# A change to a kernel

A Trainium2 kernel in raw Bass. Each change is traced through the code before it is run; then its result is given, and at the end why.

## The inputs

The reference program's inputs, by name, type and shape:

~~~text
x: float32 [32, 32, 256]
ctx_512: float32 [32, 257, 128]
L0_xattn_Wq: float32 [256, 256]
L0_xattn_bq: float32 [256]
L0_xattn_Wk: float32 [128, 256]
L0_xattn_bk: float32 [256]
L0_xattn_Wv: float32 [128, 256]
L0_xattn_bv: float32 [256]
L0_xattn_Wo: float32 [256, 256]
L0_xattn_bo: float32 [256]
L0_attn_gain: float32 []
L0_attn_w_q: float32 [256, 256]
L0_attn_w_k: float32 [256, 256]
L0_attn_w_v: float32 [256, 256]
L0_attn_w_o: float32 [256, 256]
L0_ffn_gate_w: float32 [8, 256]
L0_ffn_beta: float32 [8]
L0_ffn_gate_proj_w: float32 [8, 256, 512]
L0_ffn_up_proj_w: float32 [8, 256, 512]
L0_ffn_down_proj_w: float32 [8, 512, 256]
L0_ffn_shared_gate_w: float32 [1, 256, 512]
L0_ffn_shared_up_w: float32 [1, 256, 512]
L0_ffn_shared_down_w: float32 [1, 512, 256]
~~~

## The kernel

This version passes the check below. Parts that the changes do not touch are left out, as marked.

~~~python
import concourse.bass as bass
from concourse import mybir
from contextlib import ExitStack
F32 = mybir.dt.float32
F32R = mybir.dt.float32r
F16 = mybir.dt.float16
I32 = mybir.dt.int32
U32 = mybir.dt.uint32
ALU = mybir.AluOpType
ACT = mybir.ActivationFunctionType
AX = mybir.AxisListType
B, S, E = 32, 32, 256
LK, C = 257, 128
H, D = 16, 16
NE, M = 8, 512
P = 128
TOK = B * S
NT = TOK // P
SPT = P // S
G = 4
UW = 65
VP = 66
WW = 264
WD = WW + 16
TILES = (2 * TOK + NE * (P - 1)) // P
LN_EPS = 1e-5
MP_EPS = 1e-4
MP_MIX = 0.5 / (0.5 ** 2 + 0.5 ** 2) ** 0.5
ATT_SHIFT = -20.0
EARLY = 6
SPANS = ((0, 4), (4, 6), (6, 8))
SPANS3 = ((0, 2), (2, 6), (6, 8))
FAR = 16384.0
RW = E + 8
NR = 7
NV = 6
W4T = 3
def perceiver_kernel(nc, a, out, xs_dram, u_dram):
    ctx = ExitStack()
    with ctx:
        def sb(name, shape, dt=F32, stack=ctx):
            return stack.enter_context(nc.sbuf_tensor(name, shape, dt))
        def sem(name):
            return ctx.enter_context(nc.semaphore(name))
        quad = ctx.enter_context(nc.psum_tensor("quad", [P, 4, 512], F32))
        bank = [quad[:, i, :] for i in range(4)] + [ctx.enter_context(nc.psum_tensor(f"bank{i}", [P, 512], F32)) for i in range(4, 8)]
# ... lines 47 to 75 left out
        xnT = sb("xnT", [P, 2, TOK], F32, st)
        x = sb("x", [P, NT, E], F32, st)
        xrows = sb("xrows", [P, NT, RW], F32, st)
# ... lines 79 to 111 left out
        sc = ExitStack()
        wdn = sb("wdn", [P, NE, 4, E], F32, sc)
# ... lines 114 to 116 left out
        xh = [sb(f"xh{i}", [P, 2, P], F32R, sc) for i in range(2)]
        xl = [sb(f"xl{i}", [P, 2, P], F32R, sc) for i in range(2)]
# ... lines 119 to 121 left out
        yrow = [sb(f"yrow{i}", [P, E], F32, sc) for i in range(2)]
# ... lines 123 to 131 left out
        before = sb("before", [P, NE, NT + 1], F32, sc)
# ... lines 133 to 138 left out
        tend = sb("tend", [P, NE + 1], F32, sc)
        cmpj = sb("cmpj", [P, 24, NE], F32, sc)
        te_f = sb("te_f", [P, 24], F32, sc)
        te_i = sb("te_i", [P, 24], I32, sc)
        sl_f = sb("sl_f", [P, 2, NT], F32, sc)
        sl_i = sb("sl_i", [P, 2, NT], I32, sc)
        sb("spacer", [P, 640], F32, sc)
        wgu = sb("wgu", [P, NE, 2, 2, M], F32, sc)
        sdn = sb("sdn", [P, 4, E], F32, sc)
        sg_only = ExitStack()
        sgu = sb("sgu", [P, 2, 2, M], F32, sg_only)
        sg_only.close()
        wl1 = sb("wl1", [P, 2, 2, M], F32R, sc)
        sc.close()
        st.close()
        sr = ExitStack()
        wh = [sb(f"wh{i}", [P, 2, 2, M], F32R, sr) for i in range(2)]
        sb("spacer2", [P, NT, E], F32, sr)
        wl = [sb("wl0", [P, 2, 2, M], F32R, sr), wl1]
        sr.close()
        def s_(names):
            return [sem(n) for n in names.split()]
# ... lines 161 to 181 left out
        qn_ok, SB_ps, exb, far_ok, OB_ps, oc_out, OT_ps, o_out, W2_ps, x3_ok = s_("qn_ok SB_ps exb far_ok OB_ps oc_out OT_ps o_out W2_ps x3_ok")
        LG_ps, lg_out, LGT_ps, both_ok, RK_ps, gl_ok, ge_ok, te_ok, slot_ok, scat = s_("LG_ps lg_out LGT_ps both_ok RK_ps gl_ok ge_ok te_ok slot_ok scat")
        row_in = s_("row_in0 row_in1 row_in2 row_in3 row_in4 row_in5 row_in6")
        g_hit, g_sel, added, info_ok = s_("g_hit g_sel added info_ok")
        XT_ps, xt_out, G_ps, GU_ps, silu_ok, hid_ok, HT_ps, ht_out, Y_ps, y_out = s_("XT_ps xt_out G_ps GU_ps silu_ok hid_ok HT_ps ht_out Y_ps y_out")
        stored = sem("stored")
        wh_g, wh_u, wl_g, wl_u, xh_ok, yr_out = s_("wh_g wh_u wl_g wl_u xh_ok yr_out")
        N_BIAS = 3
        x_rows = a["x"].rearrange("b s e -> (b s) e").rearrange("(t p) e -> p t e", p=P)
        out_rows = out[0:TOK, :].rearrange("(t p) e -> p t e", p=P)
        def diag(t):
            return wide[t % 2][:, :].rearrange("p (h c) -> p h c", h=4)[:, :, 0:4 * UW].rearrange("p h (g c) -> p g h c", c=UW)[:, :, :, 0:D]
        def sums(t):
            rows = wide[t % 2][:, 0:4 * WW].rearrange("p (h c) -> p h c", h=4)
            return rows[:, :, 0:4 * UW].rearrange("p h (g c) -> p g h c", c=UW)[:, :, :, UW - 1], rows[:, :, 4 * UW:WW].rearrange("p h g -> p g h")
        def wait(eng, s, v):
            if not isinstance(v, int) or v > 0:
                eng.wait_ge(s, v)
        def heads(v):
            return v.rearrange("p (h d) -> p h d", d=D)
        def pair(p):
            return slice(2 * p * P, (2 * p + 2) * P)
        def qk_bank(t):
            return bank[(0, 1, 2, 0, 5, 6, 7, 7)[t]]
        def vt_bank(p):
            return bank[(3, 3, 7, 6)[p]]
        def w2_bank(t):
            return bank[(7, 6, 7, 6, 7, 7, 6, 7)[t]]
        def ob_bank(t):
            return bank[5 - t % 2]
        def n3_bank(p):
            return bank[(6, 2, 3, 6)[p]]
        def n2_bank(p):
            return bank[6]
        def oc(t):
            return acc[:, 2 * (t % 4):2 * (t % 4) + 2, :].rearrange("p a e -> p (a e)")
        with nc.Block() as block:
            @block.sync
            def _(sp):
                def context(g):
                    sp.dma_start(cT[g % 2][:, :, :], a["ctxT"][g]).then_inc(ld_c[g % 2], 16)
# ... lines 223 to 235 left out
                def turn(n):
                    wait(sp, U_ps, n - 2)
                    for h in range(2):
                        sp.wait_ge(p_los, 2 * n + h + 1)
                        sp.dma_start(pT[n % 3][:, h, :, :], p16[n % 2][:, h, :, :, :].rearrange("p a g k -> p (a g k)"),
                                     transpose=True).then_inc(turned[n % 3], 16)
                def attended(t):
                    for j in range(4):
                        sp.wait_ge(un_out[j], 16 * (t + 1))
                    wait(sp, cat_ok, t - 1)
                    sp.dma_start(wide[t % 2][:, 0:4 * WW], u_dram[t].rearrange("(r h) c -> r (h c)", h=4)).then_inc(wide_in[t % 2], 16)
                turn(0)
# ... lines 248 to 260 left out
                sp.wait_ge(WO_ps, NT)
                sp.dma_start(sgu[:, 0, :, :], a["L0_ffn_shared_gate_w"].rearrange("a (k p) m -> p (a k) m", p=P)).then_inc(ld_s, 16)
                sp.dma_start(sgu[:, 1, :, :], a["L0_ffn_shared_up_w"].rearrange("a (k p) m -> p (a k) m", p=P)).then_inc(ld_s, 16)
                sp.dma_start(sdn[:, :, :], a["L0_ffn_shared_down_w"].rearrange("a (k p) n -> p (a k) n", p=P)).then_inc(ld_s, 16)
                sp.wait_ge(pool_k, 3)
                sp.dma_start(xs_dram.rearrange("(j p) e -> p j e", p=P),
                             pad_row[:, :].rearrange("p (a e) -> p a e", a=1).to_broadcast([P, TILES, RW])).then_inc(xs_pad, 16)
                for e in range(NE):
                    sp.dma_start(wgu[:, e, 0, :, :], a["L0_ffn_gate_proj_w"][e].rearrange("(k p) m -> p k m", p=P)).then_inc(ld_e, 16)
                    sp.dma_start(wgu[:, e, 1, :, :], a["L0_ffn_up_proj_w"][e].rearrange("(k p) m -> p k m", p=P)).then_inc(ld_e, 16)
                sp.wait_ge(W2_ps, NT)
                for e in range(NE):
                    sp.dma_start(wdn[:, e, :, :], a["L0_ffn_down_proj_w"][e].rearrange("(k p) n -> p k n", p=P)).then_inc(ld_d, 16)
                def rows_in(n):
                    sp.dma_start(xrow[n % NR][:, :], xs_dram[n * P:(n + 1) * P, :]).then_inc(row_in[n % NR], 16)
                for t in range(NT):
                    sp.wait_ge(y_out, t + 1)
                    sp.dma_start(out_rows[:, t, :], acc[:, t, :]).then_inc(stored, 16)
                    if t == NT // 2:
                        sp.wait_ge(scat, 16 * 2 * NT)
                        for n in range(NR):
                            rows_in(n)
                for n in range(NR, TILES):
                    sp.wait_ge(XT_ps, n - NR + 1)
                    sp.wait_ge(g_hit, n - NR + 1)
                    sp.wait_ge(added, 16 * (n - NR + 1))
                    rows_in(n)
                sp.wait_ge(added, 16 * TILES)
                sp.wait_ge(stored, 16 * NT)
            @block.gpsimd
            def _(pool):
                links = [0]
                def link(ins):
                    links[0] += 1
                    ins.then_inc(pool_c, 1)
                    pool.wait_ge(pool_c, links[0])
# ... lines 297 to 303 left out
                link(pool.affine_select(out=head_mask[:, :, :], in_=head_mask[:, :, :], compare_op=ALU.is_ge, fill=0.0,
                                        base=15, pattern=[[16, 8], [0, 16]], channel_multiplier=-1))
                pool.tensor_tensor(out=mask4[:, :], in0=head_mask[:, 0:4, 0], in1=head_mask[:, 4:8, 0], op=ALU.add).then_inc(mask_ok, 1)
                for i in range(NV):
                    for v, one in ((v_hi, 1.0), (v_lo, 0.0)):
# ... lines 309 to 318 left out
                link(pool.memset(xrows[:, :, E:RW], 0.0))
                pool.iota(xrows[:, :, E:E + 1].bitcast(I32), pattern=[[P, NT], [0, 1]], base=0, channel_multiplier=1).then_inc(pool_k, 1)
                link(pool.memset(pad_row[:, :], 0.0))
                pool.iota(pad_row[:, E:E + 1].bitcast(I32), pattern=[[1, 1]], base=TOK, channel_multiplier=1).then_inc(pool_k, 1)
                def split(n, h):
                    h2 = slice(2 * h, 2 * h + 2)
                    pool.wait_ge(exps, 4 * n + 2 * h + 2)
                    if h == 0 and n >= 2:
                        pool.wait_ge(turned[(n - 2) % 3], 32 * ((n - 2) // 3 + 1))
                    pool.tensor_scalar(out=p16[n % 2][:, h, 0, :, :], in0=prob[n % 4][:, h2, 0:256], scalar1=1.0, scalar2=0.0,
                                       op0=ALU.mult, op1=ALU.add).then_inc(p_his, 1)
                    pool.wait_ge(p_his, 2 * n + h + 1)
                    pool.tensor_tensor(out=p16[n % 2][:, h, 1, :, :], in0=prob[n % 4][:, h2, 0:256], in1=p16[n % 2][:, h, 0, :, :],
                                       op=ALU.subtract).then_inc(p_los, 1)
                def bias(t):
                    pool.wait_ge(ln_rows, t + 1)
                    pool.tensor_tensor(out=x[:, t, :], in0=x[:, t, :], in1=bo_f[:, :], op=ALU.add).then_inc(res_bias, 1)
# ... lines 336 to 347 left out
                for n in range(B):
                    t, j = divmod(n, 4)
                    split(n, 0)
                    split(n, 1)
                    wait(pool, un_out[j], 16 * t)
                    pool.tensor_copy(un[j][:, 4 * UW:WW], prob[n % 4][:, :, 256:257].rearrange("p g a -> p (g a)")).then_inc(p_last, 1)
                    if n == 3:
# ... lines 355 to 373 left out
                for t in range(NT):
                    for r in range(2):
                        pool.indirect_dma_start(xs_dram, bass.IndirectOffsetOnAxis(ap=sl_i[:, r, t:t + 1], axis=0),
                                                xrows[:, t, :], None).then_inc(scat, 16)
                pool.wait_ge(stored, 16 * NT)
                for n in range(TILES):
                    pool.wait_ge(yr_out, n + 1)
                    wait(pool, added, 16 * n)
                    pool.indirect_dma_start(out, bass.IndirectOffsetOnAxis(ap=xrow[n % NR][:, E:E + 1].bitcast(I32), axis=0),
                                            yrow[n % 2][:, :], None, compute_op=ALU.add).then_inc(added, 16)
            @block.scalar
            def _(act):
                def copy(o, i):
                    return act.activation(o, i, ACT.Copy)
                def deviation(done, signal, i, span):
                    tiles = slice(*span)
                    act.wait_ge(done, i + 1)
                    act.activation(ln_rs[:, tiles], ln_mv[:, tiles, 1], ACT.Sqrt, bias=eps_ln[:, 0:1]).then_inc(signal, 1)
                def n2_out_(p):
                    act.wait_ge(N2_ps, p + 1)
                    copy(xnT[:, :, pair(p)], n2_bank(p)[:, :].rearrange("p (k n) -> p k n", k=2)).then_inc(n2_out, 1)
                def n3_out_(p):
                    act.wait_ge(N3_ps, p + 1)
                    copy(xnT[:, :, pair(p)], n3_bank(p)[:, :].rearrange("p (k n) -> p k n", k=2)).then_inc(n3_out, 1)
                def qk_out_(t):
                    act.wait_ge(QK_ps, t + 1)
                    wait(act, ss_ok, t - 1)
                    act.activation(sq[t % 2][:, :], qk_bank(t)[:, :], ACT.Square).then_inc(sq_ok, 1)
                    copy(qk[:, t, :], qk_bank(t)[:, :]).then_inc(qk_out, 1)
                def vt_out_(p):
                    act.wait_ge(VT_ps, p + 1)
                    copy(vT[:, :, 8 * p:8 * p + 8, 0:S], vt_bank(p)[:, :].rearrange("p (h b s) -> p h b s", h=2, b=8)).then_inc(vt_out, 1)
                def oc_(t):
                    act.wait_ge(OB_ps, t + 1)
                    wait(act, OT_ps, t - 3)
                    copy(oc(t), ob_bank(t)[:, :]).then_inc(oc_out, 1)
                def table(kind, i):
                    act.activation(spare[:, i:i + 1], eps_ln[:, :], kind)
                def root(g):
                    tiles = slice(*SPANS[g])
                    act.wait_ge(ss_ok, SPANS[g][1])
                    act.activation(rn[:, tiles, :], ss[:, tiles, :], ACT.Sqrt).then_inc(rt_ok, 1)
                def weights_(t):
                    act.wait_ge(SB_ps, t + 1)
                    if t == 0:
                        act.wait_ge(p_los, 2 * B)
                        act.wait_ge(p_last, B)
                    elif t >= 4:
                        act.wait_ge(OB_ps, t - 3)
                    act.activation(prob[t % 4][:, :, 0:256], quad[:, :, 0:256], ACT.Exp, bias=shift_c[:, 0:1]).then_inc(exb, 1)
                def first_norm(i, tiles):
                    act.wait_ge(ln1_stat, i + 1)
                    act.activation(ln_rs[:, tiles], ln_mv[:, tiles, 1], ACT.Sqrt, bias=eps_ln[:, 0:1]).then_inc(ln1_dev, 1)
                def k_out(m, f):
                    act.wait_ge((K0_ps, K1_ps)[f], m + 1)
                    wait(act, S_ps, 2 * (m - 3) + f + 1)
                    act.activation(kT[m % 3][:, f, :], bank[6 + f][:, 0:LK], ACT.Identity, bias=bqkv[:, 1, f:f + 1]).then_inc((k0_out, k1_out)[f], 1)
                def v_hi_(m):
                    act.wait_ge(V_ps, m + 1)
                    wait(act, U_ps, m - NV + 1)
                    copy(v_hi[m % NV][:, :, :, 0:64].rearrange("p t g d -> p (t g) d"), bank[5][:, :].rearrange("p (n d) -> p n d", d=64)).then_inc(v_his, 1)
                def lnt_out_(t):
                    act.wait_ge(LNT_ps, t + 1)
                    copy(xnT[:, :, t * P:(t + 1) * P], bank[4][:, 0:2 * P].rearrange("p (k n) -> p k n", k=2)).then_inc(lnt_out, 1)
                def cc_out_(t):
                    act.wait_ge(CC_ps, t + 1)
                    copy(ccT[t % 2][:, :, :], bank[4][:, 0:2 * P].rearrange("p (k n) -> p k n", k=2)).then_inc(cc_out, 1)
                def exp_(m, h):
                    act.wait_ge(mx, 2 * m + h + 1)
                    if h == 0:
                        wait(act, p_los, 2 * (m - 3))
                        wait(act, p_last, m - 3)
                    for g in (2 * h, 2 * h + 1):
                        act.activation(prob[m % 4][:, g, :], quad[:, g, 0:LK], ACT.Exp, bias=negmax[m % 4][:, g:g + 1]).then_inc(exps, 1)
                def u_out_(n):
                    act.wait_ge(U_ps, n + 1)
                    wait(act, un_out[n % 4], 16 * (n // 4))
                    copy(un[n % 4][:, 0:4 * UW], bank[7][:, 0:4 * UW]).then_inc(u_out, 1)
# ... lines 452 to 475 left out
                for n in range(B - 3):
# ... lines 477 to 501 left out
                    if t in (W4T, W4T + 1) and j < 2:
                        i = 2 * (t - W4T) + j
                        act.wait_ge(w4_ps, i + 1)
                        copy(w4T[:, i % 2, 2 * (i // 2):2 * (i // 2) + 2, :], bank[4][:, :].rearrange("p (w o) -> p w o", w=2)).then_inc(w4_ok, 1)
                    if n == B - 5:
                        n2_out_(0)
# ... lines 508 to 532 left out
                root(1)
                weights_(3)
                oc_(2)
                n2_out_(3)
                weights_(4)
                oc_(3)
                weights_(5)
                qk_out_(6)
                table(ACT.Sqrt, 1)
                qk_out_(7)
                root(2)
                deviation(n3_stat, n3_dev, 0, SPANS3[0])
                table(ACT.Exp, 2)
                vt_out_(3)
# ... lines 547 to 558 left out
                def silu(q):
                    s = q % 2
                    act.wait_ge(G_ps, q + 1)
                    wait(act, hid_ok, q - 1)
                    act.activation(sg[s][:, :], bank[2 * s][:, :], ACT.Silu).then_inc(silu_ok, 1)
                def hidden(q):
                    act.wait_ge(HT_ps, q + 1)
                    wait(act, Y_ps, q - 1)
                    copy(hT[q % 2][:, :, :], bank[5][:, :].rearrange("p (k n) -> p k n", k=4)).then_inc(ht_out, 1)
                def high(k):
                    e = act.value_load(te_i[0:1, k:k + 1], min_val=0, max_val=NE - 1)
                    if k > 0:
                        act.wait_ge(GU_ps, NT + k - 1)
                    for n in range(2):
                        copy(wh[k % 2][:, n, :, :], wgu[:, bass.ds(e, 1), n, :, :].rearrange("p a k m -> p (a k) m")).then_inc((wh_g, wh_u)[n], 1)
                def y_(q):
                    s = q % 2
                    k = q - NT
                    act.wait_ge(Y_ps, q + 1)
                    wait(act, added, 16 * (k - 1))
                    act.wait_ge(g_sel, k + 1)
                    act.activation(yrow[s][:, :], bank[6 + s][:, 0:E], ACT.Copy, scale=gsel[k % NR][:, 0:1]).then_inc(yr_out, 1)
                silu(0)
                n3_out_(3)
                silu(1)
                act.wait_ge(LG_ps, 1)
                copy(acc[:, 0, :], bank[4][:, 0:E]).then_inc(lg_out, 1)
                hidden(0)
                silu(2)
                table(ACT.Exp, 6)
                act.wait_ge(gl_ok, 1)
                act.activation(gate[:, :, :], gate[:, :, :], ACT.Exp, scale=-1.0).then_inc(ge_ok, 1)
                hidden(1)
                table(ACT.Silu, 7)
                for q in range(2, NT - 1):
                    silu(q + 1)
                    hidden(q)
                    if q == NT - 3:
                        act.wait_ge(te_ok, 1)
                        act.wait_ge(ld_e, 16 * 2 * NE)
                        high(0)
                for q in range(NT - 1, NT + TILES):
                    if q + 2 < NT + TILES:
                        high(q + 2 - NT)
                    if q > NT:
                        y_(q - 1)
                    if q + 1 < NT + TILES:
                        silu(q + 1)
                    hidden(q)
                y_(NT + TILES - 1)
            @block.vector
            def _(dve):
                links = [0]
                def link(ins):
                    links[0] += 1
                    ins.then_inc(dve_c, 1)
                    dve.wait_ge(dve_c, links[0])
                def tt(o, i0, i1, op):
                    return dve.tensor_tensor(out=o, in0=i0, in1=i1, op=op)
                def first_stats(tiles):
                    for t in tiles:
                        last = dve.bn_stats(ln_st[:, t, :], x[:, t, :])
                    link(last)
                    for t in tiles:
                        last = dve.bn_aggr(ln_mv[:, t, :], ln_st[:, t, :])
                    last.then_inc(ln1_stat, 1)
                def first_norm(i, span):
                    dve.wait_ge(ln1_dev, i + 1)
                    link(dve.reciprocal(ln_rs[:, span], ln_rs[:, span]))
                def masked_q(t):
                    dve.wait_ge(Q_ps, t + 1)
                    wait(dve, S_ps, 8 * (t - 1))
                    for f in range(2):
                        dve.scalar_tensor_tensor(out=qm[t % 2][:, f, :, :, :].rearrange("p b q h -> p (b q) h"),
                                                 in0=bank[4][:, f * P:(f + 1) * P].rearrange("p (q a) -> p q a", a=1).to_broadcast([P, P, 4]),
                                                 scalar=bqkv[:, 0, f:f + 1],
                                                 in1=mask4[:, :].rearrange("p (a h) -> p a h", a=1).to_broadcast([P, P, 4]),
                                                 op0=ALU.add, op1=ALU.mult).then_inc(qm_ok, 1)
                def v_lo_(m):
                    dve.wait_ge(v_his, m + 1)
                    tt(v_lo[m % NV][:, :, :, 0:64].rearrange("p t g d -> p (t g) d"), bank[5][:, :].rearrange("p (n d) -> p n d", d=64),
                       v_hi[m % NV][:, :, :, 0:64].rearrange("p t g d -> p (t g) d"), ALU.subtract).then_inc(v_los, 1)
                def max_(m, h):
                    dve.wait_ge(S_ps, 2 * m + h + 1)
                    dve.tensor_reduce(negmax[m % 4][:, 2 * h:2 * h + 2], quad[:, 2 * h:2 * h + 2, 0:LK], axis=AX.X, op=ALU.max,
                                      negate=True).then_inc(mx, 1)
                def sums_(t):
                    dve.wait_ge(wide_in[t % 2], 16 * (t // 2 + 1))
                    total, plast = sums(t)
                    link(tt(den[t % 2][:, :, :], total, plast, ALU.add))
                    dve.reciprocal(den[t % 2][:, :, :], den[t % 2][:, :, :]).then_inc(den_ok, 1)
                def last_key(t):
                    dve.wait_ge(VL_ps, t + 1)
                    tt(cat[t % 2][:, :].rearrange("p (g h d) -> p g h d", g=G, h=4), bank[4][:, 0:E].rearrange("p (g h d) -> p g h d", g=G, h=4),
                       sums(t)[1].rearrange("p g (h a) -> p g h a", a=1).to_broadcast([P, G, 4, D]), ALU.mult).then_inc(vl_out, 1)
                def cat_(t):
                    c4 = cat[t % 2][:, :].rearrange("p (g h d) -> p g h d", g=G, h=4)
                    dve.wait_ge(vl_out, t + 1)
                    dve.wait_ge(den_ok, t + 1)
                    link(tt(c4, c4, diag(t), ALU.add))
                    tt(c4, c4, den[t % 2][:, :, :].rearrange("p g (h a) -> p g h a", a=1).to_broadcast([P, G, 4, D]), ALU.mult).then_inc(cat_ok, 1)
                def x2_(t):
                    dve.wait_ge(WO_ps, t + 1)
                    dve.wait_ge(res_bias, t + 1)
                    tt(x[:, t, :], x[:, t, :], bank[4][:, 0:E], ALU.add).then_inc(x2_ok, 1)
                def x2_stats(t):
                    dve.wait_ge(x2_ok, t + 1)
                    dve.bn_stats(ln_st[:, t, :], x[:, t, :]).then_inc(x2_st, 1)
                def first_rows(t):
                    dve.tensor_scalar(out=xn[:, t, :], in0=x[:, t, :], scalar1=ln_mv[:, t, 0:1], scalar2=ln_rs[:, t:t + 1],
                                      op0=ALU.subtract, op1=ALU.mult).then_inc(ln_rows, 1)
                def gather(span, signal):
                    for t in range(*span):
                        last = dve.bn_aggr(ln_mv[:, t, :], ln_st[:, t, :])
                    last.then_inc(signal, 1)
                def invert(i, signal, span):
                    tiles = slice(*span)
                    dve.wait_ge(signal, i + 1)
                    link(dve.reciprocal(ln_rs[:, tiles], ln_rs[:, tiles]))
                def norm_rows(t, signal):
                    dve.tensor_scalar(out=xn[:, t, :], in0=x[:, t, :], scalar1=ln_mv[:, t, 0:1], scalar2=ln_rs[:, t:t + 1],
                                      op0=ALU.subtract, op1=ALU.mult).then_inc(signal, 1)
                def ss_(t):
                    dve.wait_ge(sq_ok, t + 1)
                    dve.tensor_reduce(ss[:, t, :], sq[t % 2][:, :].rearrange("p (h d) -> p h d", d=D), axis=AX.X, op=ALU.add).then_inc(ss_ok, 1)
                def scales(g):
                    tiles = slice(*SPANS[g])
                    r = rn[:, tiles, :]
                    dve.wait_ge(rt_ok, g + 1)
                    link(dve.tensor_scalar(out=r, in0=r, scalar1=D ** -0.5, scalar2=MP_EPS, op0=ALU.mult, op1=ALU.add))
                    link(dve.reciprocal(r, r))
                    link(dve.scalar_tensor_tensor(out=rw[:, tiles, :], in0=r[:, :, 0:H], scalar=S ** -0.5, in1=r[:, :, H:2 * H],
                                                  op0=ALU.mult, op1=ALU.mult))
                def qn_(t):
                    dve.wait_ge(qk_out, t + 1)
                    tt(heads(qk[:, t, 0:E]), heads(qk[:, t, 0:E]), rw[:, t, :].rearrange("p (h a) -> p h a", a=1).to_broadcast([P, H, D]),
                       ALU.mult).then_inc(qn_ok, 1)
                def o_(t):
                    dve.wait_ge(OT_ps, t + 1)
                    link(dve.reciprocal(rden[t % 2][:, :], ob_bank(t)[:, E:E + 8]))
                    tt(oT[:, :, t * P:(t + 1) * P].rearrange("p h (b s) -> p h b s", b=4),
                       ob_bank(t)[:, 0:E].rearrange("p (h b s) -> p h b s", h=2, b=4),
                       rden[t % 2][:, :].rearrange("p (h b a) -> p h b a", h=2, a=1).to_broadcast([P, 2, 4, S]), ALU.mult).then_inc(o_out, 1)
                def x3_(t):
                    dve.wait_ge(W2_ps, t + 1)
                    link(tt(xn[:, t, :], xn[:, t, :], w2_bank(t)[:, 0:E], ALU.add))
                    dve.scalar_tensor_tensor(out=x[:, t, :], in0=xn[:, t, :], scalar=MP_MIX, in1=x[:, t, :], op0=ALU.mult,
                                             op1=ALU.add).then_inc(x3_ok, 1)
                def x3_stats(t):
                    dve.wait_ge(x3_ok, t + 1)
                    last = dve.bn_stats(ln_st[:, t, :], x[:, t, :])
                    if t in (1, 5, 7):
                        link(last)
                def up(q):
                    s = q % 2
                    dve.wait_ge(silu_ok, q + 1)
                    dve.wait_ge(GU_ps, q + 1)
                    wait(dve, HT_ps, q - 1)
                    tt(hid[s][:, :], sg[s][:, :], bank[2 * s + 1][:, :], ALU.mult).then_inc(hid_ok, 1)
                def y_(q):
                    s = q % 2
                    dve.wait_ge(Y_ps, q + 1)
                    tt(acc[:, q, :], x[:, q, :], bank[6 + s][:, 0:E], ALU.add).then_inc(y_out, 1)
# ... lines 722 to 885 left out
                link(dve.tensor_copy(lg[:, :, :].rearrange("p (g c) e -> p g c e", c=2), logits))
                tt(both[:, :, :], oh[:, 0, :, :], oh[:, 1, :, :], ALU.add).then_inc(both_ok, 1)
                link(tt(tmp[:, :, :, :], oh[:, :, :, :], lg[:, :, :].rearrange("p (a t) e -> p a t e", a=1).to_broadcast([P, 2, NT, NE]), ALU.mult))
                dve.tensor_reduce(gate[:, :, :], tmp[:, :, :, :], axis=AX.X, op=ALU.add).then_inc(gl_ok, 1)
                dve.wait_ge(pool_k, 3)
                dve.tensor_copy(xrows[:, :, E + 1:E + 3], tidx[:, :, 0:2])
# ... lines 892 to 906 left out
                link(dve.tensor_scalar(out=gate[:, :, :], in0=gate[:, :, :], scalar1=1.0, scalar2=None, op0=ALU.add))
                dve.reciprocal(xrows[:, :, E + 3:E + 5].rearrange("p t r -> p r t"), gate[:, :, :]).then_inc(info_ok, 1)
                up(2)
                y_(0)
# ... lines 911 to 913 left out
                link(dve.tensor_reduce(te_f[:, :], cmpj[:, :, :], axis=AX.X, op=ALU.add))
                dve.tensor_scalar(out=te_i[:, :], in0=te_f[:, :], scalar1=float(NE - 1), scalar2=None, op0=ALU.min).then_inc(te_ok, 1)
                def xt_(k):
                    dve.wait_ge(XT_ps, k + 1)
                    row = xrow[k % NR]
                    dve.scalar_tensor_tensor(out=ghit[k % 2][:, :], in0=row[:, E + 1:E + 3], scalar=te_f[:, k:k + 1], in1=row[:, E + 3:E + 5],
                                             op0=ALU.is_equal, op1=ALU.mult).then_inc(g_hit, 1)
                    wait(dve, GU_ps, NT + k - 1 if k >= 2 else 0)
                    dve.tensor_copy(xh[k % 2][:, :, :], bank[4][:, 0:256].rearrange("p (k n) -> p k n", k=2)).then_inc(xh_ok, 1)
                    dve.wait_ge(xh_ok, k + 1)
                    tt(xl[k % 2][:, :, :], bank[4][:, 0:256].rearrange("p (k n) -> p k n", k=2), xh[k % 2][:, :, :].bitcast(F32),
                       ALU.subtract).then_inc(xt_out, 1)
                    dve.wait_ge(g_hit, k + 1)
                    dve.tensor_reduce(gsel[k % NR][:, :], ghit[k % 2][:, :], axis=AX.X, op=ALU.add).then_inc(g_sel, 1)
                def low(k):
                    e = dve.value_load(te_i[0:1, k:k + 1], min_val=0, max_val=NE - 1)
                    for n in range(2):
                        dve.wait_ge((wh_g, wh_u)[n], k + 1)
                        tt(wl[k % 2][:, n, :, :], wgu[:, bass.ds(e, 1), n, :, :].rearrange("p a k m -> p (a k) m"), wh[k % 2][:, n, :, :].bitcast(F32),
                           ALU.subtract).then_inc((wl_g, wl_u)[n], 1)
                for q in range(2, NT - 1):
                    up(q + 1)
                    if q == NT - 2:
                        xt_(0)
                    y_(q)
                    if q == NT - 3:
                        dve.wait_ge(te_ok, 1)
                        dve.wait_ge(scat, 16 * 2 * NT)
                        low(0)
                for k in range(-1, TILES):
                    if k + 2 < TILES:
                        low(k + 2)
                        xt_(k + 2)
                    if k + 1 < TILES:
                        up(NT + k + 1)
                    if k < 0:
                        y_(NT - 1)
            @block.tensor
            def _(pe):
                def mm(o, l, r, first=True, last=True):
                    return pe.matmul(o, l, r, start=first, stop=last)
                def k_(m, f):
                    if f == 0:
                        if m % 4 == 0:
                            pe.wait_ge(ld_c[m // 4 % 2], 16 * (m // 8 + 1))
                        wait(pe, k0_out, m)
                    elif m < 4:
                        wait(pe, k1_out, m)
                    else:
                        pe.wait_ge(u_out, m - 3)
                    mm(bank[6 + f][:, 0:LK], wk[:, f * P:(f + 1) * P], cT[m // 4 % 2][:, m % 4, :]).then_inc((K0_ps, K1_ps)[f], 1)
                def v_(m):
                    wait(pe, v_los, m)
                    for kt in range(2):
                        last = mm(bank[5][:, kt * E:(kt + 1) * E], cT[m // 4 % 2][:, m % 4, kt * P:(kt + 1) * P], wv[:, :])
                    last.then_inc(V_ps, 1)
                def s_(m, h):
                    t, j = divmod(m, 4)
                    pe.wait_ge((k0_out, k1_out)[h], m + 1)
                    if j == 0:
                        pe.wait_ge(qm_ok, 2 * t + h + 1)
                    if m > 0:
                        pe.wait_ge(exps, 4 * (m - 1) + 2 * h + 2)
                    for r in range(2):
                        rows = slice(64 * r, 64 * r + 64)
                        last = mm(quad[:, 2 * h + r, 0:LK], qm[t % 2][rows, h, j, :, :].rearrange("p q h -> p (q h)"), kT[m % 3][rows, h, :])
                    last.then_inc(S_ps, 1)
                def u_(n):
                    pe.wait_ge(turned[n % 3], 32 * (n // 3 + 1))
                    pe.wait_ge(v_los, n + 1)
                    pe.wait_ge(k1_out, min(n + 4, B))
                    wait(pe, u_out, n)
                    for g in range(G):
                        h, r = divmod(g, 2)
# ... lines 988 to 993 left out
                def lnt_(t):
                    pe.wait_ge(ln_rows, t + 1)
                    for f in range(2):
                        last = pe.transpose(bank[4][:, f * P:(f + 1) * P], xn[:, t, f * P:(f + 1) * P], ident[:, :])
                    last.then_inc(LNT_ps, 1)
                def q_(t):
                    pe.wait_ge(lnt_out, t + 1)
                    for f in range(2):
                        for k in range(2):
                            last = mm(bank[4][:, f * P:(f + 1) * P], wq[:, k, f * P:(f + 1) * P], xnT[:, k, t * P:(t + 1) * P], k == 0, k == 1)
                    last.then_inc(Q_ps, 1)
                def w4_(i):
                    half, k = divmod(i, 2)
                    pe.wait_ge(w4_n, 8)
                    for w in range(2):
                        for o in range(2):
                            last = pe.transpose(bank[4][:, w * E + o * P:w * E + (o + 1) * P], wraw[:, 2 * half + w, o, k * P:(k + 1) * P], ident[:, :])
                    last.then_inc(w4_ps, 1)
                def vl_(t):
                    pe.wait_ge(cl_ok, 1)
                    mm(bank[4][:, 0:E], clb[:, 4 * t:4 * t + 4, :].rearrange("f b s -> f (b s)"), wv[:, :]).then_inc(VL_ps, 1)
                def cc_(t):
                    pe.wait_ge(cat_ok, t + 1)
                    for f in range(2):
                        last = pe.transpose(bank[4][:, f * P:(f + 1) * P], cat[t % 2][:, f * P:(f + 1) * P], ident[:, :])
                    last.then_inc(CC_ps, 1)
                def wo_(t):
                    pe.wait_ge(cc_out, t + 1)
                    for k in range(2):
                        last = mm(bank[4][:, 0:E], ccT[t % 2][:, k, :], wo[:, k, :], k == 0, k == 1)
                    last.then_inc(WO_ps, 1)
# ... lines 1025 to 1066 left out
                def transposed(dst, p):
                    for k in range(2):
                        for i in range(2):
                            last = pe.transpose(dst[:, (2 * k + i) * P:(2 * k + i + 1) * P], xn[:, 2 * p + i, k * P:(k + 1) * P], ident[:, :])
                    return last
                def n2_(p):
                    pe.wait_ge(n2_rows, 2 * p + 2)
                    if p == 0:
                        pe.wait_ge(k0_out, B)
                    elif p == 3:
                        pe.wait_ge(qk_out, 6)
                    else:
                        pe.wait_ge(n2_out, p)
                    transposed(n2_bank(p), p).then_inc(N2_ps, 1)
# ... lines 1081 to 1138 left out
                def ot_(t):
                    pe.wait_ge(oc_out, t + 1)
                    for k in range(2):
                        pe.transpose(ob_bank(t)[:, k * P:(k + 1) * P], oc(t)[:, k * P:(k + 1) * P], ident[:, :])
                    for k in range(2):
                        last = mm(ob_bank(t)[:, E + 4 * k:E + 4 * k + 4], oc(t)[:, E + k * P:E + (k + 1) * P],
                                  ident[:, :].rearrange("p (b s) -> p b s", s=S)[:, :, 0])
                    last.then_inc(OT_ps, 1)
                def w2_(t):
# ... lines 1148 to 1158 left out
                    else:
                        pe.wait_ge(x3_ok, {4: 3, 5: 5, 7: 6}[t])
                    for k in range(2):
                        last = mm(w2_bank(t)[:, 0:E], oT[:, k, t * P:(t + 1) * P], w4T[:, k, 3, :], k == 0, k == 1)
                    last.then_inc(W2_ps, 1)
                def n3_(p):
                    pe.wait_ge(n3_rows, 2 * p + 2)
                    if p == 0:
                        pe.wait_ge(x3_ok, 4)
                    elif p == 3:
                        pe.wait_ge(x3_ok, 7)
                    transposed(n3_bank(p), p).then_inc(N3_ps, 1)
                def lg_():
                    pe.wait_ge(n3_out, NT // 2)
                    pe.wait_ge(ld_g, 32)
                    pe.wait_ge(o_out, NT)
                    for k in range(2):
                        for g in range(4):
                            last = mm(bank[4][S * g:S * g + S, 0:E], gwT[:, k, :], xnT[:, k, pair(g)], k == 0, k == 1)
                    last.then_inc(LG_ps, 1)
                def lgt_():
                    pe.wait_ge(lg_out, 1)
                    for c in range(2):
                        last = pe.transpose(bank[4][:, E + c * P:E + (c + 1) * P], acc[:, 0, c * P:(c + 1) * P], ident[:, :])
                    last.then_inc(LGT_ps, 1)
                te = {}
                def expert(k):
                    te[k] = pe.value_load(te_i[0:1, k:k + 1], min_val=0, max_val=NE - 1)
                def up_half(q, n):
                    s = q % 2
                    if n == 0:
                        wait(pe, silu_ok, q - 1)
                    else:
                        wait(pe, hid_ok, q - 1)
                    o = bank[2 * s + n][:, :]
                    if q < NT:
                        for k in range(2):
                            last = mm(o, xnT[:, k, q * P:(q + 1) * P], sgu[:, n, k, :], k == 0, k == 1)
                    else:
                        if n == 0:
                            pe.wait_ge(xt_out, q - NT + 1)
                        pe.wait_ge((wl_g, wl_u)[n], q - NT + 1)
                        for k in range(2):
                            mm(o, xh[s][:, k, :], wh[s][:, n, k, :], k == 0, False)
                            mm(o, xh[s][:, k, :], wl[s][:, n, k, :], False, False)
                            last = mm(o, xl[s][:, k, :], wh[s][:, n, k, :], False, k == 1)
                    last.then_inc(G_ps if n == 0 else GU_ps, 1)
                def hidden(q):
                    pe.wait_ge(hid_ok, q + 1)
                    wait(pe, ht_out, q)
                    for k in range(4):
                        last = pe.transpose(bank[5][:, k * P:(k + 1) * P], hid[q % 2][:, k * P:(k + 1) * P], ident[:, :])
                    last.then_inc(HT_ps, 1)
                def down(q):
                    s = q % 2
                    pe.wait_ge(ht_out, q + 1)
                    wait(pe, y_out, min(q - 1, NT))
                    wait(pe, yr_out, q - 1 - NT)
                    for k in range(4):
                        if q < NT:
                            r = sdn[:, k, :]
                        else:
                            r = wdn[:, bass.ds(te[q - NT], 1), k, :].rearrange("p a m -> p (a m)")
                        last = mm(bank[6 + s][:, 0:E], hT[s][:, k, :], r, k == 0, k == 3)
                    last.then_inc(Y_ps, 1)
                def rows(k):
                    pe.wait_ge(row_in[k % NR], (k // NR + 1) * 16)
                    wait(pe, xt_out, k)
                    for f in range(2):
                        last = pe.transpose(bank[4][:, f * P:(f + 1) * P], xrow[k % NR][:, f * P:(f + 1) * P], ident[:, :])
                    last.then_inc(XT_ps, 1)
# ... lines 1230 to 1347 left out
                mm(bank[4][:, 64:128], ones[:, :], both[:, :, :].rearrange("p t e -> p (t e)"))
                mm(bank[4][:, 128:192], tri[:, :], both[:, :, :].rearrange("p t e -> p (t e)")).then_inc(RK_ps, 1)
                hidden(1)
                up_half(2, 1)
                down(1)
                up_half(3, 0)
                for q in range(2, NT - 1):
                    if q > 2:
                        up_half(q + 1, 0)
                    hidden(q)
                    if q == NT - 2:
                        rows(0)
                    up_half(q + 1, 1)
                    down(q)
                pe.wait_ge(te_ok, 1)
                for k in range(-1, TILES):
                    q = NT + k
                    if k + 1 < TILES:
                        up_half(q + 1, 0)
                        expert(k + 1)
                    hidden(q)
                    if k + 2 < TILES:
                        rows(k + 2)
                    if k + 1 < TILES:
                        up_half(q + 1, 1)
                    if k == 0:
                        pe.wait_ge(ld_d, 16 * NE)
                    down(q)
_INS = ['x', 'L0_xattn_Wq', 'L0_xattn_Wk', 'L0_xattn_Wv', 'L0_xattn_Wo', 'L0_xattn_bo', 'L0_attn_gain', 'L0_attn_w_q', 'L0_attn_w_k', 'L0_attn_w_v', 'L0_attn_w_o',
        'L0_ffn_beta', 'L0_ffn_gate_proj_w', 'L0_ffn_up_proj_w', 'L0_ffn_down_proj_w',
        'L0_ffn_shared_gate_w', 'L0_ffn_shared_up_w', 'L0_ffn_shared_down_w']
def kernel(**inputs):
# ... lines 1380 to 1391 left out
    for name, v in given.items():
# ... lines 1393 to 1396 left out
        aps[name] = nc.dram_tensor(f"in_{name}", v.shape, _mybir.dt.from_np(v.dtype), kind="ExternalInput").ap()
    out = nc.dram_tensor("out_0", (TOK + P, E), F32, kind="ExternalOutput").ap()
    xs = nc.dram_tensor("routed_rows", [TILES * P, RW], F32).ap()
    attended = nc.dram_tensor("attended", [NT, 4 * P, WW], F32).ap()
# ... lines 1401 to 1404 left out
~~~

## The check

Each version is built for the chip and then run in the instruction-level simulator with its race detector on. The run must end, and the outputs must be finite and agree with the reference within bounds. A version can fail by a data race, a semaphore race, a deadlock, NaN or inf, wrong values, a read of memory that it has not written, or a refusal by the build. The simulator fills memory that was never written with NaN and refuses most reads of bytes that still belong to an earlier tile.

## Change 1, to the kernel above

~~~diff
--- before.py
+++ after.py
@@ -33,6 +33,8 @@
 FAR = 16384.0
 RW = E + 8
 NR = 7
+NS = NT - 1
+LAST = NS + TILES
 NV = 6
 W4T = 3
 def perceiver_kernel(nc, a, out, xs_dram, u_dram):
@@ -142,13 +144,11 @@
         te_i = sb("te_i", [P, 24], I32, sc)
         sl_f = sb("sl_f", [P, 2, NT], F32, sc)
         sl_i = sb("sl_i", [P, 2, NT], I32, sc)
-        sb("spacer", [P, 640], F32, sc)
         wgu = sb("wgu", [P, NE, 2, 2, M], F32, sc)
         sdn = sb("sdn", [P, 4, E], F32, sc)
-        sg_only = ExitStack()
-        sgu = sb("sgu", [P, 2, 2, M], F32, sg_only)
-        sg_only.close()
+        sgu = sb("sgu", [P, 2, 2, M], F32, sc)
         wl1 = sb("wl1", [P, 2, 2, M], F32R, sc)
+        xlast = sb("xlast", [P, 2, P], F32, sc)
         sc.close()
         st.close()
         sr = ExitStack()
@@ -185,7 +185,7 @@
         g_hit, g_sel, added, info_ok = s_("g_hit g_sel added info_ok")
         XT_ps, xt_out, G_ps, GU_ps, silu_ok, hid_ok, HT_ps, ht_out, Y_ps, y_out = s_("XT_ps xt_out G_ps GU_ps silu_ok hid_ok HT_ps ht_out Y_ps y_out")
         stored = sem("stored")
-        wh_g, wh_u, wl_g, wl_u, xh_ok, yr_out = s_("wh_g wh_u wl_g wl_u xh_ok yr_out")
+        wh_g, wh_u, wl_g, wl_u, xh_ok, yr_out, xlast_ok = s_("wh_g wh_u wl_g wl_u xh_ok yr_out xlast_ok")
         N_BIAS = 3
         x_rows = a["x"].rearrange("b s e -> (b s) e").rearrange("(t p) e -> p t e", p=P)
         out_rows = out[0:TOK, :].rearrange("(t p) e -> p t e", p=P)
@@ -273,7 +273,9 @@
                     sp.dma_start(wdn[:, e, :, :], a["L0_ffn_down_proj_w"][e].rearrange("(k p) n -> p k n", p=P)).then_inc(ld_d, 16)
                 def rows_in(n):
                     sp.dma_start(xrow[n % NR][:, :], xs_dram[n * P:(n + 1) * P, :]).then_inc(row_in[n % NR], 16)
-                for t in range(NT):
+                sp.wait_ge(x3_ok, NT)
+                sp.dma_start(out_rows[:, NS, :], x[:, NS, :]).then_inc(stored, 16)
+                for t in range(NS):
                     sp.wait_ge(y_out, t + 1)
                     sp.dma_start(out_rows[:, t, :], acc[:, t, :]).then_inc(stored, 16)
                     if t == NT // 2:
@@ -285,7 +287,7 @@
                     sp.wait_ge(g_hit, n - NR + 1)
                     sp.wait_ge(added, 16 * (n - NR + 1))
                     rows_in(n)
-                sp.wait_ge(added, 16 * TILES)
+                sp.wait_ge(added, 16 * (TILES + 1))
                 sp.wait_ge(stored, 16 * NT)
             @block.gpsimd
             def _(pool):
@@ -380,7 +382,11 @@
                     pool.wait_ge(yr_out, n + 1)
                     wait(pool, added, 16 * n)
                     pool.indirect_dma_start(out, bass.IndirectOffsetOnAxis(ap=xrow[n % NR][:, E:E + 1].bitcast(I32), axis=0),
-                                            yrow[n % 2][:, :], None, compute_op=ALU.add).then_inc(added, 16)
+                                            yrow[(NS + n) % 2][:, :], None, compute_op=ALU.add).then_inc(added, 16)
+                pool.wait_ge(yr_out, TILES + 1)
+                pool.wait_ge(added, 16 * TILES)
+                pool.indirect_dma_start(out, bass.IndirectOffsetOnAxis(ap=xrows[:, NS, E:E + 1].bitcast(I32), axis=0),
+                                        yrow[LAST % 2][:, :], None, compute_op=ALU.add).then_inc(added, 16)
             @block.scalar
             def _(act):
                 def copy(o, i):
@@ -536,8 +542,8 @@
                 n2_out_(3)
                 weights_(4)
                 oc_(3)
+                qk_out_(6)
                 weights_(5)
-                qk_out_(6)
                 table(ACT.Sqrt, 1)
                 qk_out_(7)
                 root(2)
@@ -568,14 +574,19 @@
                 def high(k):
                     e = act.value_load(te_i[0:1, k:k + 1], min_val=0, max_val=NE - 1)
                     if k > 0:
-                        act.wait_ge(GU_ps, NT + k - 1)
+                        act.wait_ge(GU_ps, NS + k - 1)
+                    if k == 1:
+                        act.wait_ge(xlast_ok, 1)
                     for n in range(2):
                         copy(wh[k % 2][:, n, :, :], wgu[:, bass.ds(e, 1), n, :, :].rearrange("p a k m -> p (a k) m")).then_inc((wh_g, wh_u)[n], 1)
                 def y_(q):
                     s = q % 2
-                    k = q - NT
+                    k = q - NS
                     act.wait_ge(Y_ps, q + 1)
                     wait(act, added, 16 * (k - 1))
+                    if q == LAST:
+                        copy(yrow[s][:, :], bank[6 + s][:, 0:E]).then_inc(yr_out, 1)
+                        return
                     act.wait_ge(g_sel, k + 1)
                     act.activation(yrow[s][:, :], bank[6 + s][:, 0:E], ACT.Copy, scale=gsel[k % NR][:, 0:1]).then_inc(yr_out, 1)
                 silu(0)
@@ -590,22 +601,23 @@
                 act.activation(gate[:, :, :], gate[:, :, :], ACT.Exp, scale=-1.0).then_inc(ge_ok, 1)
                 hidden(1)
                 table(ACT.Silu, 7)
-                for q in range(2, NT - 1):
+                copy(xlast[:, :, :], xnT[:, :, NS * P:NT * P]).then_inc(xlast_ok, 1)
+                for q in range(2, NS - 1):
                     silu(q + 1)
                     hidden(q)
-                    if q == NT - 3:
+                    if q == NS - 2:
                         act.wait_ge(te_ok, 1)
                         act.wait_ge(ld_e, 16 * 2 * NE)
                         high(0)
-                for q in range(NT - 1, NT + TILES):
-                    if q + 2 < NT + TILES:
-                        high(q + 2 - NT)
-                    if q > NT:
+                for q in range(NS - 1, LAST + 1):
+                    if q + 2 < LAST:
+                        high(q + 2 - NS)
+                    if q > NS:
                         y_(q - 1)
-                    if q + 1 < NT + TILES:
+                    if q < LAST:
                         silu(q + 1)
                     hidden(q)
-                y_(NT + TILES - 1)
+                y_(LAST)
             @block.vector
             def _(dve):
                 links = [0]
@@ -918,7 +930,7 @@
                     row = xrow[k % NR]
                     dve.scalar_tensor_tensor(out=ghit[k % 2][:, :], in0=row[:, E + 1:E + 3], scalar=te_f[:, k:k + 1], in1=row[:, E + 3:E + 5],
                                              op0=ALU.is_equal, op1=ALU.mult).then_inc(g_hit, 1)
-                    wait(dve, GU_ps, NT + k - 1 if k >= 2 else 0)
+                    wait(dve, GU_ps, NS + k - 1 if k >= 2 else 0)
                     dve.tensor_copy(xh[k % 2][:, :, :], bank[4][:, 0:256].rearrange("p (k n) -> p k n", k=2)).then_inc(xh_ok, 1)
                     dve.wait_ge(xh_ok, k + 1)
                     tt(xl[k % 2][:, :, :], bank[4][:, 0:256].rearrange("p (k n) -> p k n", k=2), xh[k % 2][:, :, :].bitcast(F32),
@@ -931,23 +943,21 @@
                         dve.wait_ge((wh_g, wh_u)[n], k + 1)
                         tt(wl[k % 2][:, n, :, :], wgu[:, bass.ds(e, 1), n, :, :].rearrange("p a k m -> p (a k) m"), wh[k % 2][:, n, :, :].bitcast(F32),
                            ALU.subtract).then_inc((wl_g, wl_u)[n], 1)
-                for q in range(2, NT - 1):
+                for q in range(2, NS - 1):
                     up(q + 1)
-                    if q == NT - 2:
+                    if q == NS - 2:
                         xt_(0)
                     y_(q)
-                    if q == NT - 3:
-                        dve.wait_ge(te_ok, 1)
-                        dve.wait_ge(scat, 16 * 2 * NT)
-                        low(0)
+                dve.wait_ge(te_ok, 1)
+                dve.wait_ge(scat, 16 * 2 * NT)
+                low(0)
                 for k in range(-1, TILES):
                     if k + 2 < TILES:
                         low(k + 2)
                         xt_(k + 2)
-                    if k + 1 < TILES:
-                        up(NT + k + 1)
+                    up(NS + k + 1)
                     if k < 0:
-                        y_(NT - 1)
+                        y_(NS - 1)
             @block.tensor
             def _(pe):
                 def mm(o, l, r, first=True, last=True):
@@ -1191,13 +1201,15 @@
                     else:
                         wait(pe, hid_ok, q - 1)
                     o = bank[2 * s + n][:, :]
-                    if q < NT:
+                    if q < NS or q == LAST:
+                        if q == LAST:
+                            pe.wait_ge(xlast_ok, 1)
                         for k in range(2):
-                            last = mm(o, xnT[:, k, q * P:(q + 1) * P], sgu[:, n, k, :], k == 0, k == 1)
+                            last = mm(o, xnT[:, k, q * P:(q + 1) * P] if q < NS else xlast[:, k, :], sgu[:, n, k, :], k == 0, k == 1)
                     else:
                         if n == 0:
-                            pe.wait_ge(xt_out, q - NT + 1)
-                        pe.wait_ge((wl_g, wl_u)[n], q - NT + 1)
+                            pe.wait_ge(xt_out, q - NS + 1)
+                        pe.wait_ge((wl_g, wl_u)[n], q - NS + 1)
                         for k in range(2):
                             mm(o, xh[s][:, k, :], wh[s][:, n, k, :], k == 0, False)
                             mm(o, xh[s][:, k, :], wl[s][:, n, k, :], False, False)
@@ -1212,13 +1224,13 @@
                 def down(q):
                     s = q % 2
                     pe.wait_ge(ht_out, q + 1)
-                    wait(pe, y_out, min(q - 1, NT))
-                    wait(pe, yr_out, q - 1 - NT)
+                    wait(pe, y_out, min(q - 1, NS))
+                    wait(pe, yr_out, q - 1 - NS)
                     for k in range(4):
-                        if q < NT:
+                        if q < NS or q == LAST:
                             r = sdn[:, k, :]
                         else:
-                            r = wdn[:, bass.ds(te[q - NT], 1), k, :].rearrange("p a m -> p (a m)")
+                            r = wdn[:, bass.ds(te[q - NS], 1), k, :].rearrange("p a m -> p (a m)")
                         last = mm(bank[6 + s][:, 0:E], hT[s][:, k, :], r, k == 0, k == 3)
                     last.then_inc(Y_ps, 1)
                 def rows(k):
@@ -1351,24 +1363,25 @@
                 up_half(2, 1)
                 down(1)
                 up_half(3, 0)
-                for q in range(2, NT - 1):
+                for q in range(2, NS - 1):
                     if q > 2:
                         up_half(q + 1, 0)
                     hidden(q)
-                    if q == NT - 2:
+                    if q == NS - 2:
                         rows(0)
                     up_half(q + 1, 1)
                     down(q)
                 pe.wait_ge(te_ok, 1)
-                for k in range(-1, TILES):
-                    q = NT + k
+                for k in range(-1, TILES + 1):
+                    q = NS + k
+                    if q < LAST:
+                        up_half(q + 1, 0)
                     if k + 1 < TILES:
-                        up_half(q + 1, 0)
                         expert(k + 1)
                     hidden(q)
                     if k + 2 < TILES:
                         rows(k + 2)
-                    if k + 1 < TILES:
+                    if q < LAST:
                         up_half(q + 1, 1)
                     if k == 0:
                         pe.wait_ge(ld_d, 16 * NE)
~~~

### Trace

1. Hunks in order.
 - Constants NS=7 and LAST=NS+TILES. TILES=(2048+1016)//128=23, so LAST=30.
 - SBUF: `spacer` (2560 B) goes, `sgu` stays allocated instead of sharing bytes with `wl1`, and `xlast` (1024 B) is new. `wgu` and `sdn` move down 2560 B.
 - Semaphore `xlast_ok` is new.
 - sync: `x[:, NS, :]` is stored to `out` after `x3_ok`, there are seven `acc` stores, and the last `added` wait is one DMA higher.
 - gpsimd: yrow parity changes, and one more accumulating DMA is indexed by `xrows[:, NS, E:E+1]`.
 - scalar: `qk_out_(6)` precedes `weights_(5)`. `high`, `y_` and the loops shift by one, and the `xlast` copy is new.
 - vector: `xt_`, `low(0)` and the `up` loop shift.
 - tensor: `up_half`, `down` and the loops shift. Tile 30 uses `xlast`, `sgu` and `sdn`.

2. Space. Growth is 8192+1024-2560=6656 B. The total cannot be formed, because lines 47-75 and 79-111 are left out. `wgu` now starts 2560 B lower, over whatever an earlier stack held there, and its loads are issued after `WO_ps` reaches NT and `pool_k` reaches 3. Is a buffer of the second attention still live under those bytes? The layout lines are not printed, so this remains a residual risk.

3. The `sr` overlay. `wh0`, `wh1`, `spacer2` and `wl0` are 8192 B each. `xnT` is 8192 B, `x` is 8192 B and `xrows` is 8*264*4=8448 B, in a row. `spacer2` has the shape of `x`, which `y_` still reads. That places `wh1` over `xnT` and `wl0` over `xrows`. The old waits agree: `high(1)` waited for all shared up-projections, and `low(0)` waits for `scat`.

4. Does `wl0` destroy the index of the new final DMA? `xrows[:, 7, 256]` lies at (7*264+256)*4=8416 B, and `wl0` ends at 8192 B. The index bytes 8416-8419 survive. They hold the iota values 896..1023, since from column E on of tile 7 DVE writes only columns E+1 to E+4. The indices are unique within the DMA, as the Trainium skill's DMA page requires of an accumulating scatter.

5. Does `wh1` destroy `xnT` too early? `high(1)` waits `GU_ps>=7`, so tiles 0..6 have been multiplied, and `xlast_ok>=1`, so tile 7 has been copied. Router reads precede the last of these multiplications in PE order. `high(1)` is therefore closed.
 The copy reads what `n3_out_(3)` wrote on the same engine. Between them ACT waits `LG_ps>=1`, and `lg_` waits `n3_out>=4`, so completion is ordered.

6. `sgu` and `wl1`. Tile 30 reads `sgu` long after `low(1)` writes `wl1`. `sgu` is now allocated in `sc` alongside `wl1`, so the two are disjoint. `sdn` and `xlast` are likewise disjoint from the `sr` buffers. PE waits `xlast_ok` at LAST. All three are F32 in SBUF, with K=128, and each output is one bank or less.

7. First trips of the new order.
 - PE q=5: `up_half(6,0)`, `hidden(5)`, `rows(0)`. `rows(0)` needs `row_in[0]`, which SP issues at t=4 after `y_out>=5` and `scat>=256`. `y_(4)` is in DVE's q=4 trip and needs `down(4)`, which PE issued before. There is no cycle.
 - Is bank 4 free for `rows(0)`? The row load follows the scatters, which follow the slots computed from bank 4, so it is ordered.
 - DVE q=5: `up(6)`, `xt_(0)`, `y_(5)`, then `low(0)`. `y_(5)` needs `down(5)`, the last act of PE's q=5 trip. `low(0)` needs `wh_g>=1` from `high(0)`, placed after ACT's `hidden(5)`.
 - PE k=-1: `up_half(7,0)` waits `xt_out>=1` and `wl_g>=1`, both from the steps above. `rows(1)` waits `xt_out>=1`.
 - ACT q=6: `high(1)`, `silu(7)`, `hidden(6)`. DVE: `low(1)`, `xt_(1)`, `up(7)`, `y_(6)`. `down(6)` waits `ht_out>=7`, which needs `silu(7)`, which needs `G_ps>=8`, already issued. This advances.

8. A middle trip. `high(2)` waits `GU_ps>=8`, which is routed tile 0, the last reader of `wh[0]`. `xt_(2)` waits `GU_ps>=8` before it rewrites `xh[0]`. `low(k)` inherits this through `wh_g`. `down(8)` waits `y_out>=7`, covering tile 6 in bank 6. `down(9)` waits `yr_out>=1`, covering tile 7 in bank 7. `y_out` ends at 7, and no wait asks for 8.

9. Last trips. ACT q=27 runs `high(22)`, and q=29 runs `silu(30)`. Then come `hidden(30)` and `y_(30)`, with `y_(29)` before them. DVE k=22 gives `up(30)`. PE k=22 issues `up_half(30,·)` without `expert(23)`, and k=23 issues `hidden(30)` and `down(30)`. `te[q-NS]` is read only up to index 22. Each count meets its loop.

10. yrow. ACT writes `yrow[q%2]`, and Pool reads `yrow[(NS+n)%2]`, which is the same slot. `y_(30)` has k=23 and waits `added>=352`, meaning n=0..21 are done. n=21 is q=28, the previous user of slot 0. Pool's last DMA waits `yr_out>=24` and `added>=368`.
 gsel: `xt_(k)` overwrites the slot of k-7. Its wait for tile k-2 follows `down(NS+k-4)` in PE order, which needs `yr_out>=k-5`, so k-7 has been read.

11. Output. `stored` receives 1+7 DMAs, and Pool waits for all 128 before the first accumulate, so no partial count is trusted. `x[:, 7, :]` is final once `x3_ok` is 8, and `spacer2` keeps it intact. Row sums are then x + routed + shared, as before. SP's last `added` wait is 16*24, matching 24 accumulating DMAs.

12. Can the `qk_out_(6)` swap block? It needs `QK_ps>=7` and `ss_ok>=5`, now before exb reaches 6. If PE issued `ob_(5)` before `qk_(6)` there would be a cycle. The order of these calls and the bodies of `qk_`, `sb_` and `ob_` are left out, so no finding can rest on it. Bank 7 is still read by ACT under `QK_ps`.

13. Weighing. Every printed counter, parity and overlay closes. The riskiest new access is the late index read from `xrows` beneath `wl0`, closed by offset 8416 against 8192. The unseen points are the bytes where `spacer` stood, the total space, and PE's order around `qk_(6)`. The forecast is a pass, with a data race from the shifted `wgu` as the main alternative.

Verdict before the run: it passes the check (chance of passing: 72 in 100).

### Result

The version read memory that it had not written, or went out of bounds.

~~~text
RuntimeError: Attempt to read data for sbuf tensor xh1 (id: 114) accessed memory that's potentially conflicting with
  - prob2 (line 44, 
~~~

## Trying a fix

The message says that a read through `xh1` touches bytes which may belong to `prob2`; it is cut within the entry for `prob2`, whose "line 44" is the last number shown. DVE, ACT and DVE again fill `xh[k % 2]` with `xl[k % 2]`, `wh[k % 2]` and `wl[k % 2]` by the routed index k. `up_half` reads all four by `s = q % 2`. With q = NT + k the two agreed, since NT is 8. The change makes q = NS + k with NS = 7: routed tile 0 is q = 7, so PE reads `xh[1]` while only `xh[0]` is filled and awaited. Step 8 calls `wh[0]` its slot wrongly. The operands need parity (q - NS) % 2; the bank `o` must keep q % 2, as `silu` and `up` do. Turning the writers would touch more lines. `yrow` was already turned.

~~~diff
--- before.py
+++ after.py
@@ -1212,7 +1212,8 @@
                         pe.wait_ge((wl_g, wl_u)[n], q - NS + 1)
                         for k in range(2):
-                            mm(o, xh[s][:, k, :], wh[s][:, n, k, :], k == 0, False)
-                            mm(o, xh[s][:, k, :], wl[s][:, n, k, :], False, False)
-                            last = mm(o, xl[s][:, k, :], wh[s][:, n, k, :], False, k == 1)
+                            i = (q - NS) % 2
+                            mm(o, xh[i][:, k, :], wh[i][:, n, k, :], k == 0, False)
+                            mm(o, xh[i][:, k, :], wl[i][:, n, k, :], False, False)
+                            last = mm(o, xl[i][:, k, :], wh[i][:, n, k, :], False, k == 1)
                     last.then_inc(G_ps if n == 0 else GU_ps, 1)
                 def hidden(q):
~~~

Routed tile 0 now reads slot 0, covered by `xt_out` and `wl_g` at 1, and tile 1 reads slot 1. The reuse waits `GU_ps >= NS + k - 1` end exactly at routed tile k - 2, the last reader of the slot. No count or byte is added. The remaining risk is a later fault that the stop hid, such as the late index read from `xrows` or the bytes under `xlast`; the printed orders close, so a pass is likely. Chance of passing: 86 in 100.

The patched version passed the check.

The pass confirms that matching the operand slots was enough, and that the forecast's late `xrows` read and the bytes under `xlast` raised no error; the patched version was not run on a chip. The patch cures the fault, adds no wait and gives up no part of the change. `wl_g` covers only the gate half; the up half waits `wl_u`. The `qk_out_(6)` move was not tested alone.

## Why change 1 failed

A two-slot operand must be read from the slot into which its producers put that tile, and its waits must count that same tile. The rule comes from the code's own indexing. Before the change the even offset NT kept q and k at one parity. A chip has no such refusal: on the first tile it would multiply leftover or half-replaced bytes and weights from the wrong slot, giving wrong values (not run).

The trace in hindsight. Step 8 went wrong: "`high(2)` waits `GU_ps>=8`, which is routed tile 0, the last reader of `wh[0]`." It never evaluated `wh[s]` at q = 7. Its claims about `xh[0]` and about what `low(k)` inherits rest on the same assumption. Step 5's "`high(1)` is therefore closed" is also too wide: it settles the bytes of `xnT`, but in the failing version tile q = 7 reads `wh[1]`, and no wait orders that read against `high(1)` writing it. Step 7 counted the waits `xt_out>=1` and `wl_g>=1` without asking which buffer they guard. Step 10 made exactly this parity check for `yrow`, where the diff rewrites the index to `(NS + n) % 2`; the same test on the unchanged lines with `xh[s]`, `wh[s]`, `wl[s]` and `xl[s]` would have shown the mismatch. Step 13's "Every printed counter, parity and overlay closes" is therefore false. The alternative it named, a race from the shifted `wgu`, is not what the message reports, and the patched version passes with `wgu` where the change put it.

To carry over. When a change alters the offset between a loop index and a tile index by an odd amount, evaluate every two-slot subscript on both the producing and consuming engines for the first tile, including subscripts in lines the diff leaves unchanged.
